# A change to a kernel

A Trainium2 kernel in raw Bass for eight cores. Each change is traced through the code before it is run; then its result is given, and at the end why.

## The inputs

From the reference program:

~~~python
kernel_name = 'mk_recurrent_d1_jaxref_1024_bf49bd'
def setup_inputs(seed: int = 0):
    np.random.seed(seed)
    _w = jnp.asarray
    def _L0_attn_setup():
        import jax, jax.numpy as jnp
        import numpy as np
        EPS = float(np.finfo(np.float32).eps)
        SEQ_LEN = 2048
        NUM_HEADS = 16
        DIM_EMB = 1024
        DIM_HEAD = DIM_EMB // NUM_HEADS
        DIM_K = DIM_EMB
        BATCH = 2
        def cosine_positional_encoding(seq_len, dim):
            idx = jnp.arange(seq_len, dtype=jnp.float32)
            scale = 1.0 / (10000.0 ** (jnp.arange(0, dim, 2, dtype=jnp.float32) / dim) + EPS)
            ang = idx[:, None] * scale[None, :]
            return jnp.stack([jnp.sin(ang), jnp.cos(ang)], axis=-1).reshape(seq_len, dim)
        key = jax.random.key(seed)
        ks = jax.random.split(key, 5)
        s = DIM_EMB ** (-0.5)
        return {'x': jax.random.normal(ks[0], (BATCH, SEQ_LEN, DIM_EMB), dtype=jnp.float32), 'Wq': jax.random.normal(ks[1], (DIM_EMB, DIM_EMB), dtype=jnp.float32) * s, 'Wk': jax.random.normal(ks[2], (DIM_EMB, DIM_EMB), dtype=jnp.float32) * s, 'Wv': jax.random.normal(ks[3], (DIM_EMB, DIM_EMB), dtype=jnp.float32) * s, 'Wo': jax.random.normal(ks[4], (DIM_EMB, DIM_EMB), dtype=jnp.float32) * s}
    _L0_attn_in = _L0_attn_setup()
    def _L0_ffn_setup():
        import jax, jax.numpy as jnp
        import numpy as np
        DIM = 1024
        HIDDEN = 3072
        SCALE = 1.0 / 127.0
        def _dequant(w_int, dtype):
            return w_int.astype(dtype) * jnp.asarray(SCALE, dtype)
        key = jax.random.key(seed)
        k_x, k_g, k_u, k_d = jax.random.split(key, 4)
        x = jax.random.normal(k_x, (4, 2048, DIM), dtype=jnp.float32)
        w_gate = jax.random.randint(k_g, (HIDDEN, DIM), -127, 128, dtype=jnp.int32)
        w_up = jax.random.randint(k_u, (HIDDEN, DIM), -127, 128, dtype=jnp.int32)
        w_down = jax.random.randint(k_d, (DIM, HIDDEN), -127, 128, dtype=jnp.int32)
        return {'x': x, 'w_gate': w_gate, 'w_up': w_up, 'w_down': w_down}
    _L0_ffn_in = _L0_ffn_setup()
    _d = {
        "L0_attn_x": _L0_attn_in["x"],
        "L0_attn_Wq": _L0_attn_in["Wq"],
        "L0_attn_Wk": _L0_attn_in["Wk"],
        "L0_attn_Wv": _L0_attn_in["Wv"],
        "L0_attn_Wo": _L0_attn_in["Wo"],
        "L0_ffn_w_gate": _L0_ffn_in["w_gate"],
        "L0_ffn_w_up": _L0_ffn_in["w_up"],
        "L0_ffn_w_down": _L0_ffn_in["w_down"],
    }
    _x0 = _d["L0_attn_x"]
    _d["L0_attn_x"] = jax.random.normal(jax.random.fold_in(jax.random.key(seed), 1), (4, 4096, 1024), dtype=_x0.dtype)
    del _x0
    return _d
~~~

## The kernel

This version passes the check below. Parts that the changes do not touch are left out, as marked.

~~~python
import math
import numpy as np
import ml_dtypes
from contextlib import ExitStack
import concourse.bass as bass
import concourse.mybir as mybir
from concourse.bass_utils import run_bass_kernel_spmd
F32 = mybir.dt.float32
BF16 = mybir.dt.bfloat16
I32 = mybir.dt.int32
AF = mybir.ActivationFunctionType
ALU = mybir.AluOpType
AX = mybir.AxisListType
NB, S, E, NP, HID = 4, 4096, 1024, 8, 3072
EC = E // 128
HC = HID // 128
OWN = S // 2
NT = S // 128
OT = OWN // 128
NJ = 4
SM = 1.0 / math.sqrt(E)
SCLAMP = 1280.0
CG = 0.25 / 127.0 ** 3
NCORES = 2 * NB
def core_rows(t):
    tiles = np.arange(NT)
    rows = (tiles[:, None] * 128 + np.arange(128)[None, :])
    return rows[t::2].reshape(-1), rows[1 - t::2].reshape(-1)
def pos_table():
    EPS = float(np.finfo(np.float32).eps)
# ... lines 31 to 36 left out
    pos = pos_table()
    def columns(w, n):
        return w.reshape(EC, 128, E // n, n).transpose(2, 1, 0, 3)
    def hidden(w):
        return w.reshape(HC, 128, EC, 128).transpose(0, 3, 2, 1)
# ... lines 42 to 44 left out
        wqk=np.ascontiguousarray(np.stack([columns(Wk, 128), columns(Wq, 128)], axis=2)
                                 ).reshape(NP, 128, 2 * E),
        wv=np.ascontiguousarray(columns(Wv, 256)).reshape(NP // 2, 128, 2 * E),
        wo=np.ascontiguousarray(Wo),
# ... lines 49 to 77 left out
STEP = [(p, j, i, pieces) for p in range(NP) for j in range(NJ)
        for i, pieces in enumerate(block_steps(j))]
LEN = [len(block_steps(j)) for j in range(NJ)]
PAIR = sum(LEN)
NSTEP = len(STEP)
NBATCH = NSTEP // 2
PB = PAIR // 2
def is_first(k):
    return STEP[k][2] == 0
def is_last(k):
    return STEP[k][2] == LEN[STEP[k][1]] - 1
def block_of(k):
    return NJ * STEP[k][0] + STEP[k][1]
def masks_of(k):
    return [x for x in STEP[k][3] if x[4] is not None]
MASKED_BY = np.cumsum([len(masks_of(k)) for k in range(NSTEP)]).tolist()
def pair_pieces(p, v_units):
    kq = [("k", p, g) for g in range(8)] + [("q", p, g) for g in range(NJ)]
    v_units = list(v_units)
    out, owed = [], None
    for i, u in enumerate(kq):
        out += [[(u, 0)], [(u, 1)]]
        if owed:
            out[-1].append((owed, None))
        owed = ("n", p, i // 4) if i % 4 == 3 else None
        if v_units:
            out.append([(v_units.pop(0), None)])
            if owed:
                out[-1].append((owed, None))
                owed = None
    if owed:
        out.append([(owed, None)])
    out.append([(u, None) for u in v_units[:1]] + [(("b", p, 0), None)])
    out += [[(u, None)] for u in v_units[1:]]
    return out
MORE = [3, 5, 11, 20, 22, 30]
LESS = [0, 7, 13, 17, 25, 29, 31, 33]
FIRST = pair_pieces(0, [("v", 0, c) for c in range(NT)])
FILL = [[] for _ in range(NBATCH)]
for _p in range(NP - 1):
    _v = [("v", _p // 2 + 1, c) for c in range(16 * (_p % 2), 16 * (_p % 2) + 16)] if _p < 6 else []
    _pieces = pair_pieces(_p + 1, _v)
    _slots = sorted(list(range(PB)) + MORE) if _v else [b for b in range(PB) if b not in LESS]
    for _b, _piece in zip(_slots, _pieces, strict=True):
        FILL[PB * _p + _b] += _piece
for _q, _at in ((0, 7), (1, 15), (2, 24)):
    for _e in range(EC if _q < 2 else EC - 3):
        FILL[PB * (NP - 1) + _at + _e].append((("o", _q, _e), None))
LATE = [(("o", 2, _e), None) for _e in range(EC - 3, EC)]
END = [(("o", 3, _e), None) for _e in range(EC)]
UNIT = {}
for _piece in FIRST + FILL + [LATE, END]:
    for _u, _half in _piece:
        if _half in (None, 1):
            UNIT[_u] = len(UNIT)
def kq_ready(p):
    return 1 + max(UNIT[("k", p, 7)], UNIT[("q", p, NJ - 1)])
def v_ready(p):
    return 1 + UNIT[("v", p // 2, NT - 1)]
GU = ([(0, 0), (1, 0)] + [(0, 1), (1, 1), (2, 0), (2, 1)]
      + [(0, 2), (1, 2), (2, 2), (3, 0), (3, 1), (3, 2)] + [(h, 3) for h in range(4)]
      + [(h, q) for h in range(4, HC) for q in range(4)])
GU_AT = {hq: u for u, hq in enumerate(GU)}
LN_OWN = {0: 1, 2: 2, 6: 3}
LN_AT = {g: 18 + 16 * (g - 4) for g in range(4, 8)}
def stats_after(u):
    return [4 * g + u - a for g, a in LN_AT.items() if 0 <= u - a < 4]
def norm_after(u):
    return [4 * g + u - a - 5 for g, a in LN_AT.items() if 0 <= u - a - 5 < 4]
def turn_after(u):
    return [4 * g + u - a - 6 for g, a in LN_AT.items() if 0 <= u - a - 6 < 4]
def build_program():
    nc = bass.Bass("TRN2", target_bir_lowering=False)
    d = {}
    for name, shape, dt in (
# ... lines 153 to 157 left out
        d[name] = nc.dram_tensor(name, shape, dt, kind="ExternalInput").ap()
    d["out_t"] = nc.dram_tensor("out_t", [E, OWN], F32, kind="ExternalOutput").ap()
    gsp = nc.dram_tensor("g_spill", [E, OWN], F32, kind="Internal").ap()
# ... lines 161 to 163 left out
    BASE = 16512
    XN, H = 0, 65536
    TA, WR, XR, NB_, SMALL = 163840, 172032, 188416, 204800, 208896
    def at(name, offset, shape, dt=BF16):
        return nc.alloc_sbuf_tensor_at(name, [128] + shape, dt, offset=BASE + offset)
    def halves(t, n):
        return t[:].rearrange("p (a b) -> p a b", a=n)
# ... lines 171 to 180 left out
    ao = halves(at("ao", H, [NP * OWN]), NP)
    kk = [at(f"kk{i}", H + 32768 + 8192 * i, [S]) for i in range(2)]
    qq = [at(f"qq{i}", H + 49152 + 4096 * i, [OWN]) for i in range(2)]
    ex = [at(f"ex{i}", H + 57344 + 2048 * i, [1024]) for i in range(4)]
    vv = [halves(at(f"vv{i}", a, [NT * 192]), NT)
          for i, a in enumerate((H + 65536, H + 77824, WR, H + 94208))]
    wv = [at(f"wv{i}", a, [2 * E]) for i, a in enumerate((WR + 12288, H + 90112))]
    pos = at("pos", XR, [S])
    avs = [at(f"avs{i}", XR + 8192 + 2048 * i, [512], F32) for i in range(2)]
    rs = at("rs", XR + 12288, [512], F32)
    sq = [at(f"sq{i}", a, [512]) for i, a in enumerate(
        (XR + 14336, XR + 15360, SMALL + 1376, SMALL + 2400))]
    wqk = at("wqk_s", NB_, [2 * E])
    wo = halves(at("wo_s", XN, [EC * E]), EC)
# ... lines 195 to 210 left out
    def x_tile(n):
        return xo[n] if n < OT else xr[n % 4]
    def xb_tile(n):
        return xb_own[n % 8] if n < OT else xb_oth[n % 2]
    def xn_group(g):
        return xn[g // 4][:, :, (g % 4) * 512:(g % 4 + 1) * 512]
    def xn_tile(n):
        return xn[n // OT][:, :, (n % OT) * 128:(n % OT + 1) * 128]
    with ExitStack() as top:
        e = top.enter_context
        def sem(name):
            return e(nc.semaphore(name))
        def sems(name, n):
            return [sem(f"{name}{i}") for i in range(n)]
        sc = [e(nc.psum_tensor(f"sc{i}", [128, 1024], F32)) for i in range(2)]
        av = [e(nc.psum_tensor(f"av{i}", [128, 512], F32)) for i in range(2)]
        pf = [e(nc.psum_tensor(f"pf{i}", [128, 512], F32)) for i in range(2)]
# ... lines 228 to 239 left out
        down_done, tanh2_done, g_done = sem("down_done"), sem("tanh2_done"), sem("g_done")
        g_spilled = sems("g_spilled", 2)
        pos_landed, wqk_landed, wv_landed = sem("pos_landed"), sem("wqk_landed"), sems("wv_landed", 2)
        ones_set, wo_landed = sem("ones_set"), sem("wo_landed")
        fill_full, fill_read, sq_done = sem("fill_full"), sem("fill_read"), sem("sq_done")
        spread_done, kall_done, bias_min = sem("spread_done"), sem("kall_done"), sem("bias_min")
        bias_ready = sem("bias_ready")
        sc_done, exp_done, masked, av_done = (sem("sc_done"), sem("exp_done"), sem("masked"),
                                              sem("av_done"))
        av_read, ln_done, rs_done, ao_done = (sem("av_read"), sem("ln_done"), sem("rs_done"),
                                              sem("ao_done"))
        g_landed, xt_landed = sems("g_landed", 8), sems("xt_landed", 8)
        gated, out_ready, out_stored = sem("gated"), sem("out_ready"), sems("out_stored", 8)
        def down_of(v):
            return gate[v % 3]
        def out_unit(i):
            q, ec = i // EC, i % EC
            return slice(ec * 128, (ec + 1) * 128), slice(q * 512, (q + 1) * 512)
        with nc.Block("all") as block:
            @block.sync
            def _(sync):
                sync.dma_start(out=ident[:], in_=d["ident"]).then_inc(ident_landed, 16)
                for n in range(NT):
                    if n >= OT + 4:
                        sync.wait_ge(xn_done, n - 3)
                    landed = x_landed[n] if n < OT else xr_landed[n % 4]
                    sync.dma_start(out=x_tile(n)[:], in_=x_rows[n]).then_inc(landed, 16)
                for v in range(4 * EC):
                    rows, cols = slice(v // 4 * 128, v // 4 * 128 + 128), slice(v % 4 * 512, v % 4 * 512 + 512)
                    sync.wait_ge(g_done, v + 1)
                    sync.dma_start(out=gsp[rows, cols], in_=ag[v % 2][:]).then_inc(g_spilled[v % 2], 16)
                def load(i):
                    rows, cols = out_unit(i)
                    sync.dma_start(out=gs[i % 8][:], in_=gsp[rows, cols]).then_inc(g_landed[i % 8], 16)
                    sync.dma_start(out=xs[i % 8][:], in_=d["x_t"][rows, cols]).then_inc(xt_landed[i % 8], 16)
                for par in range(2):
                    sync.wait_ge(g_spilled[par], 16 * 2 * EC)
                sync.wait_ge(fill_full, kq_ready(NP - 1))
                for i in range(8):
                    load(i)
                for i in range(4 * EC):
                    rows, cols = out_unit(i)
                    sync.wait_ge(out_ready, i + 1)
                    sync.dma_start(out=d["out_t"][rows, cols], in_=os_[i % 8][:]
                                   ).then_inc(out_stored[i % 8], 16)
                    if i + 8 < 4 * EC:
                        load(i + 8)
                for i in range(8):
                    sync.wait_ge(out_stored[i], 16 * EC // 2)
            @block.gpsimd
            def _(gpsimd):
                def hidden_done(hc):
                    gpsimd.wait_ge(up_done, 1 + max(GU_AT[hc, q] for q in range(4)))
                def scale_of(g, tile=None):
                    cols = slice(0, 4) if tile is None else slice(tile, tile + 1)
                    gpsimd.wait_ge(var_done, g + 4 if tile is None else tile + 1)
                    gpsimd.tensor_tensor(rstd[g % 2][:, cols], var[g % 2][:, cols], powers[:, cols], ALU.pow
                                         ).then_inc(rstd_done, 1)
                gpsimd.dma_start(out=wgu[0][:], in_=d["wgu"][0]).then_inc(wgu_landed[0], 16)
                gpsimd.memset(powers[:], -0.5).then_inc(powers_set, 1)
                gpsimd.wait_ge(powers_set, 1)
                for n in range(4):
                    scale_of(0, n)
                for hc in range(1, HC):
                    if hc >= 4:
                        hidden_done(hc - 4)
                    else:
                        gpsimd.wait_ge(x_landed[4 * hc - 1], 16)
                    gpsimd.dma_start(out=wgu[hc % 4][:], in_=d["wgu"][hc]).then_inc(wgu_landed[hc % 4], 16)
                    if hc < 4:
                        scale_of(hc)
                    if hc in (8, 12, 16, 20):
                        scale_of(hc // 4 + 2)
                    if hc == 21:
                        gpsimd.wait_ge(xn_done, NT)
                        gpsimd.dma_start(out=pos[:], in_=d["pos"]).then_inc(pos_landed, 16)
                        gpsimd.wait_ge(turn_done, NT)
                        gpsimd.dma_start(out=wqk[:], in_=d["wqk"][0]).then_inc(wqk_landed, 16)
                for ec in range(EC):
                    if ec < 2:
                        hidden_done(HC - 3 + ec)
                    else:
                        gpsimd.wait_ge(down_done, 4 * (ec - 1))
                    gpsimd.dma_start(out=wd[ec % 2][:], in_=d["wd"][ec]).then_inc(wd_landed[ec % 2], 16)
                    if ec == 1:
                        hidden_done(HC - 1)
                        gpsimd.dma_start(out=wv[0][:], in_=d["wv"][0]).then_inc(wv_landed[0], 16)
                gpsimd.wait_ge(down_done, 4 * EC)
                gpsimd.dma_start(out=wv[1][:], in_=d["wv"][1]).then_inc(wv_landed[1], 16)
                for i in range(4):
                    if i == 3:
                        for par in range(2):
                            gpsimd.wait_ge(g_spilled[par], 16 * 2 * EC)
                    gpsimd.memset(vv[i][:, :, 64:128], 1.0).then_inc(ones_set, 1)
                for p in range(1, NP):
                    gpsimd.wait_ge(fill_full, kq_ready(p - 1))
                    gpsimd.dma_start(out=wqk[:], in_=d["wqk"][p]).then_inc(wqk_landed, 16)
                    if p in (1, 3):
                        duo = (p + 3) // 2
                        gpsimd.wait_ge(fill_full, 1 + UNIT["v", duo - 2, NT - 1])
                        gpsimd.dma_start(out=wv[duo % 2][:], in_=d["wv"][duo]).then_inc(wv_landed[duo % 2], 16)
                gpsimd.wait_ge(fill_full, kq_ready(NP - 1))
                gpsimd.dma_start(out=wo, in_=wo_rows).then_inc(wo_landed, 16)
            @block.tensor
            def _(tensor):
# ... lines 345 to 376 left out
                for v in range(4 * EC):
# ... lines 378 to 384 left out
                    for hc in range(HC):
                        mm = tensor.matmul(down_of(v), wd[ec % 2][:, hc * 128:(hc + 1) * 128],
                                           h[:, hc, q * 512:(q + 1) * 512],
                                           start=(hc == 0), stop=(hc == HC - 1))
                    mm.then_inc(down_done, 1)
                def fill(unit, half):
                    n = UNIT[unit]
                    dst = pf[n % 2]
                    if half in (None, 0) and n >= 2:
                        tensor.wait_ge(fill_read, n - 1)
                    if unit[0] in ("k", "q"):
                        _, p, g = unit
                        if half == 0:
                            if n == 0:
                                tensor.wait_ge(turn_read, NT)
                            tensor.wait_ge(wqk_landed, 16 * (p + 1))
                        first = 0 if unit[0] == "k" else E
                        for ec in range(4 * half, 4 * half + 4):
                            mm = tensor.matmul(dst[:], wqk[:, first + ec * 128:first + (ec + 1) * 128],
                                               xn_group(g)[:, ec, :], start=(ec == 0), stop=(ec == EC - 1))
                        if half == 1:
                            mm.then_inc(fill_full, 1)
                    elif unit[0] == "v":
                        _, duo, c = unit
                        tensor.wait_ge(wv_landed[duo % 2], 16 * (duo // 2 + 1))
                        for ec in range(EC):
                            mm = tensor.matmul(dst[:, 0:256], xn_tile(c)[:, ec, :],
                                               wv[duo % 2][:, ec * 256:(ec + 1) * 256],
                                               start=(ec == 0), stop=(ec == EC - 1))
                        mm.then_inc(fill_full, 1)
                    elif unit[0] == "n":
                        _, p, i = unit
                        tensor.wait_ge(consts_landed, 48)
                        tensor.wait_ge(sq_done, 12 * p + 4 * i + 4)
                        for g in range(4):
                            mm = tensor.matmul(dst[32 * g:32 * g + 32, :], ones[:, 0:32], sq[g][:],
                                               start=True, stop=True)
                        mm.then_inc(fill_full, 1)
                    elif unit[0] == "b":
                        tensor.wait_ge(spread_done, unit[1] + 1)
                        tensor.matmul(dst[:, 0:12], ones[:], spread[:], start=True, stop=True
                                      ).then_inc(fill_full, 1)
                    else:
                        _, q, ec = unit
                        tensor.wait_ge(wo_landed, 16)
                        tensor.wait_ge(ao_done, NJ * (NP - 1) + q + 1)
                        for rc in range(NP):
                            mm = tensor.matmul(dst[:], wo[:, rc, ec * 128:(ec + 1) * 128],
                                               ao[:, rc, q * 512:(q + 1) * 512],
                                               start=(rc == 0), stop=(rc == NP - 1))
                        mm.then_inc(fill_full, 1)
                def scores(k):
                    p, j, i, pieces = STEP[k]
                    if i == 0 and j == 0:
                        tensor.wait_ge(fill_read, kq_ready(p))
                    if k >= 2:
                        tensor.wait_ge(exp_done, k - 1)
                    for slot, q0, w, c0, _ in pieces:
                        for hd in range(2):
                            mm = tensor.matmul(sc[k % 2][:, hd * 512 + c0:hd * 512 + c0 + w],
                                               kk[p % 2][hd * 64:(hd + 1) * 64, slot * 128:(slot + 1) * 128],
                                               qq[p % 2][hd * 64:(hd + 1) * 64,
                                                         j * 512 + q0:j * 512 + q0 + w],
                                               start=True, stop=True)
                    mm.then_inc(sc_done, 1)
                def values(k):
                    p, j, i, pieces = STEP[k]
                    if is_first(k):
                        if j == 0:
                            tensor.wait_ge(fill_read, v_ready(p))
                            tensor.wait_ge(ones_set, min(4, 2 * (p // 2) + 2))
                        if block_of(k) >= 1:
                            tensor.wait_ge(av_read, 2 * block_of(k))
                    tensor.wait_ge(exp_done, k + 1)
                    if masks_of(k):
                        tensor.wait_ge(masked, MASKED_BY[k])
                    for piece in pieces:
                        slot, q0, w, c0, _ = piece
                        for hd in range(2):
                            mm = tensor.matmul(av[hd][:, q0:q0 + w],
                                               vv[p % 4][:, slot, hd * 64:hd * 64 + 128],
                                               ex[k % 4][:, hd * 512 + c0:hd * 512 + c0 + w],
                                               start=is_first(k), stop=is_last(k) and piece is pieces[-1])
                    mm.then_inc(av_done, 1)
                for piece in FIRST:
                    for unit, half in piece:
                        fill(unit, half)
                for b in range(NBATCH):
                    scores(2 * b)
                    scores(2 * b + 1)
                    early = b >= 1 and is_last(2 * b - 2)
                    if early:
                        values(2 * b - 2)
                    for unit, half in FILL[b]:
                        fill(unit, half)
                    if b >= 1:
                        if not early:
                            values(2 * b - 2)
                        values(2 * b - 1)
                values(NSTEP - 2)
                values(NSTEP - 1)
                for unit, half in LATE + END:
                    fill(unit, half)
            @block.scalar
            def _(scalar):
                def turned_out(n):
                    scalar.wait_ge(turn_done, n + 1)
                    scalar.copy(xn_tile(n), turned[n % 2].rearrange("p (ec t) -> p ec t", ec=EC)
                                ).then_inc(turn_read, 1)
                scalar.wait_ge(x_landed[3], 16)
                scalar.dma_start(out=ones[:], in_=d["ones"]).then_inc(consts_landed, 16)
                scalar.dma_start(out=masks[:], in_=d["masks"]).then_inc(consts_landed, 16)
# ... lines 497 to 511 left out
                for v in range(4 * EC):
                    scalar.wait_ge(down_done, v + 1)
                    if v < 2:
                        scalar.wait_ge(silu_done, len(GU))
                    else:
                        scalar.wait_ge(g_done, v - 1)
                    scalar.activation(tg[v % 2][:], down_of(v), AF.Tanh, scale=CG).then_inc(tanh2_done, 1)
                def log_sum(blk, hd):
                    if hd == 0:
                        scalar.wait_ge(av_read, 2 * (blk + 1))
                        if blk >= 1:
                            scalar.wait_ge(ao_done, blk)
                        scalar.activation(rs[0:64, :], avs[0][64:128, :], AF.Ln).then_inc(ln_done, 1)
                    else:
                        scalar.activation(rs[64:128, :], avs[1][0:64, :], AF.Ln).then_inc(ln_done, 1)
                def reciprocal(blk):
                    scalar.wait_ge(ln_done, 2 * (blk + 1))
                    scalar.activation(rs[:], rs[:], AF.Exp, scale=-1.0).then_inc(rs_done, 1)
                for k in range(NSTEP):
                    p, j, i, _ = STEP[k]
                    if i == 0 and j == 0:
                        scalar.wait_ge(bias_ready, p + 1)
                    scalar.wait_ge(sc_done, k + 1)
                    if k >= 4:
                        scalar.wait_ge(av_done, k - 3)
# ... lines 537 to 551 left out
            def _(vector):
                def stats(n):
# ... lines 554 to 565 left out
                    if n < 4:
                        vector.wait_ge(stats_done, n + 1)
                        vector.tensor_scalar(var[g][:, i:i + 1], mv[g][:, 2 * i + 1:2 * i + 2], 1e-5, None,
                                             ALU.add).then_inc(var_done, 1)
                    elif i == 3:
                        vector.wait_ge(stats_done, n + 1)
                        vector.tensor_scalar(var[g][:], mv[g][:].rearrange("p (i two) -> p i two", two=2)[:, :, 1],
                                             1e-5, None, ALU.add).then_inc(var_done, 1)
                def normalise(n):
                    g, i = n // 4, n % 4
                    vector.wait_ge(rstd_done, n + 1 if g == 0 else g + 4)
                    if 8 <= n < OT:
                        vector.wait_ge(turn_done, n - 7)
# ... lines 579 to 583 left out
                def own_group(g):
                    for n in range(4 * g, 4 * g + 4):
                        stats(n)
                    for n in range(4 * g, 4 * g + 4):
                        normalise(n)
# ... lines 589 to 593 left out
                for u in range(len(GU)):
# ... lines 595 to 598 left out
                    vector.scalar_tensor_tensor(ag[u % 2][:], tg[u % 2][:], 1.0, gate[u % 3],
                                                ALU.add, ALU.mult).then_inc(silu_done, 1)
                    vector.wait_ge(up_done, u + 1)
                    vector.wait_ge(silu_done, u + 1)
                    vector.tensor_tensor(h[:, hc, q * 512:(q + 1) * 512], ag[u % 2][:], up[u % 3],
                                         ALU.mult).then_inc(h_done, 1)
                    for n in stats_after(u):
                        stats(n)
                    for n in norm_after(u):
                        normalise(n)
                for v in range(4 * EC):
                    vector.wait_ge(tanh2_done, v + 1)
                    if v >= 2:
                        vector.wait_ge(g_spilled[v % 2], 16 * (v // 2))
                    else:
                        vector.wait_ge(h_done, len(GU))
                    vector.scalar_tensor_tensor(ag[v % 2][:], tg[v % 2][:], 1.0, down_of(v),
                                                ALU.add, ALU.mult).then_inc(g_done, 1)
                def fill(unit):
                    n = UNIT[unit]
                    src = pf[n % 2]
                    if unit[0] in ("k", "q"):
                        kind, p, g = unit
                        dst = (kk if kind == "k" else qq)[p % 2][:, g * 512:(g + 1) * 512]
                        if n == 0:
                            vector.wait_ge(pos_landed, 16)
                        if p >= 2 and g == 0:
                            vector.wait_ge(sc_done, PAIR * (p - 1))
                        vector.wait_ge(fill_full, n + 1)
                        vector.tensor_tensor(dst, src[:], pos[:, g * 512:(g + 1) * 512], ALU.add
                                             ).then_inc(fill_read, 1)
                        vector.wait_ge(fill_read, n + 1)
                        if g % 4 == 0 and (kind, p, g) != ("k", 0, 0):
                            before = {"q": ("n", p, 1), "k": ("n", p, 0) if g else ("n", p - 1, 2)}[kind]
                            vector.wait_ge(fill_full, UNIT[before] + 1)
                        vector.tensor_tensor(sq[g % 4][:], dst, dst, ALU.mult).then_inc(sq_done, 1)
                    elif unit[0] == "v":
                        _, duo, c = unit
                        if c == 0 and duo >= 2:
                            vector.wait_ge(av_done, PAIR * 2 * (duo - 1))
                        if c == 0 and duo == 1:
                            for par in range(2):
                                vector.wait_ge(g_spilled[par], 16 * 2 * EC)
                        vector.wait_ge(fill_full, n + 1)
                        for i in range(2):
                            op = vector.tensor_copy(
                                vv[(2 * duo + i) % 4][:, c, :].rearrange("p (a b) -> p a b", a=3)[:, 0:3:2, :],
                                src[:, i * 128:(i + 1) * 128].rearrange("p (a b) -> p a b", a=2))
                        op.then_inc(fill_read, 1)
                    elif unit[0] == "n":
                        _, p, i = unit
                        vector.wait_ge(fill_full, n + 1)
                        vector.reduce_max(norm[:, i:i + 1], src[:], axis=AX.X).then_inc(fill_read, 1)
                        if i == 2:
                            vector.wait_ge(fill_read, n + 1)
                            for c in range(3):
                                op = vector.tensor_scalar(spread[:, 4 * c:4 * c + 4], sel[:], norm[:, c:c + 1],
                                                          None, ALU.mult)
                            op.then_inc(spread_done, 1)
                    elif unit[0] == "b":
                        p = unit[1]
                        vector.wait_ge(fill_full, n + 1)
                        vector.reduce_max(kall[:], src[:, 0:8], axis=AX.X).then_inc(kall_done, 1)
                        b = bias[:, NJ * p:NJ * (p + 1)]
                        vector.wait_ge(kall_done, p + 1)
                        vector.tensor_scalar(b, src[:, 8:12], kall[:, 0:1], 0.5, ALU.add, ALU.mult
                                             ).then_inc(fill_read, 1)
                        vector.wait_ge(fill_read, n + 1)
                        vector.tensor_scalar(b, b, SCLAMP, -SM, ALU.min, ALU.mult).then_inc(bias_min, 1)
                        vector.wait_ge(bias_min, p + 1)
                        vector.tensor_scalar(b, b, 12.0, None, ALU.add).then_inc(bias_ready, 1)
                    else:
                        _, q, ec = unit
                        i = EC * q + ec
                        vector.wait_ge(g_landed[i % 8], 16 * (i // 8 + 1))
                        vector.wait_ge(fill_full, n + 1)
                        if i >= 8:
                            vector.wait_ge(out_stored[i % 8], 16 * (i // 8))
                        vector.scalar_tensor_tensor(os_[i % 8][:], src[:], CG, gs[i % 8][:],
                                                    ALU.mult, ALU.mult).then_inc(fill_read, 1)
                        vector.wait_ge(xt_landed[i % 8], 16 * (i // 8 + 1))
                        vector.wait_ge(fill_read, n + 1)
                        vector.tensor_tensor(os_[i % 8][:], os_[i % 8][:], xs[i % 8][:], ALU.add
                                             ).then_inc(out_ready, 1)
                def mask(k):
                    for _, _, _, c0, m in masks_of(k):
                        part = ex[k % 4][:].rearrange("p (hd c) -> p hd c", hd=2)[:, :, c0:c0 + 128]
                        vector.wait_ge(exp_done, k + 1)
                        vector.tensor_tensor(part, part,
                                             masks[:, m * 128:(m + 1) * 128].unsqueeze(1).broadcast_to([128, 2, 128]),
                                             ALU.mult).then_inc(masked, 1)
                def block_out(blk, k):
                    vector.wait_ge(av_done, k + 1)
                    if blk >= 1:
                        vector.wait_ge(ao_done, blk)
                    for hd in range(2):
                        vector.tensor_copy(avs[hd][:], av[hd][:]).then_inc(av_read, 1)
                def block_scaled(blk):
                    p, j = blk // NJ, blk % NJ
                    vector.wait_ge(rs_done, blk + 1)
                    vector.wait_ge(av_read, 2 * (blk + 1))
                    for hd in range(2):
                        part = slice(hd * 64, (hd + 1) * 64)
                        op = vector.tensor_tensor(ao[part, p, j * 512:(j + 1) * 512], avs[hd][part, :],
                                                  rs[part, :], ALU.mult)
                    op.then_inc(ao_done, 1)
                vector.wait_ge(consts_landed, 48)
                for piece in FIRST:
                    for unit, half in piece:
                        if half != 0:
                            fill(unit)
                scaled = 0
                for b in range(NBATCH):
                    steps = [k for k in (2 * b - 2, 2 * b - 1) if k >= 0]
                    for k in steps:
                        mask(k)
                    for k in (2 * b - 8, 2 * b - 7):
                        if k >= 0 and is_last(k) and scaled <= block_of(k):
                            block_scaled(block_of(k))
                            scaled = block_of(k) + 1
                    for k in steps[:1]:
                        if is_last(k):
                            if scaled < block_of(k):
                                block_scaled(scaled)
                                scaled += 1
                            block_out(block_of(k), k)
                    for unit, half in FILL[b]:
                        if half != 0:
                            fill(unit)
                    for k in steps[1:]:
                        if is_last(k):
                            if scaled < block_of(k):
                                block_scaled(scaled)
                                scaled += 1
                            block_out(block_of(k), k)
                for k in (NSTEP - 2, NSTEP - 1):
                    mask(k)
                while scaled < NP * NJ - 1:
                    block_scaled(scaled)
                    scaled += 1
                block_out(NP * NJ - 1, NSTEP - 1)
                block_scaled(NP * NJ - 1)
                for unit, half in LATE + END:
                    fill(unit)
    return nc
def kernel(L0_attn_x, L0_attn_Wq, L0_attn_Wk, L0_attn_Wv, L0_attn_Wo,
           L0_ffn_w_gate, L0_ffn_w_up, L0_ffn_w_down):
    x = np.asarray(L0_attn_x, dtype=np.float32)
    maps, owns = host_inputs(
        x,
        np.asarray(L0_attn_Wq, np.float32), np.asarray(L0_attn_Wk, np.float32),
        np.asarray(L0_attn_Wv, np.float32), np.asarray(L0_attn_Wo, np.float32),
        np.asarray(L0_ffn_w_gate, np.int32), np.asarray(L0_ffn_w_up, np.int32),
        np.asarray(L0_ffn_w_down, np.int32))
    nc = build_program()
    res = run_bass_kernel_spmd(nc, maps, core_ids=list(range(NCORES)))
    out = np.empty((NB, S, E), np.float32)
    for c, (b, own) in enumerate(owns):
        out[b][own] = np.asarray(res.results[c]["out_t"], np.float32).T
    return out
~~~

## The check

Each version is built for the chip and then run in the instruction-level simulator with its race detector on. The run must end, and the outputs must be finite and agree with the reference within bounds. A version can fail by a data race, a semaphore race, a deadlock, NaN or inf, wrong values, a read of memory that it has not written, or a refusal by the build. The simulator fills memory that was never written with NaN and refuses most reads of bytes that still belong to an earlier tile. The race detector takes semaphore waits and drains, with what follows from them, as order. Queue order serves between TensorE's matmuls and transposes, except in the row-tile case below; on another engine it does not order a compute instruction's write after an earlier compute instruction's read, whatever the distance. It also counts as data races, when nothing orders them, two engines on one PSUM bank and 32-partition quadrant, reads included; two matmuls from different row tiles of one tiling mode into one bank and quadrant; and two Pool instructions in which different Q7 cores both read or both write the same 16 partitions, the cores being counted from each operand's start partition. A wait on an engine's compute instruction covers its earlier compute instructions. Most reads of SBUF or PSUM bytes last written under another tensor's name are refused, padding included.

## Change 1, to the kernel above

~~~diff
--- before.py
+++ after.py
@@ -110,25 +110,51 @@
     out.append([(u, None) for u in v_units[:1]] + [(("b", p, 0), None)])
     out += [[(u, None)] for u in v_units[1:]]
     return out
-MORE = [3, 5, 11, 20, 22, 30]
-LESS = [0, 7, 13, 17, 25, 29, 31, 33]
+def row_pieces(p, v_units):
+    out = []
+    v_sets = [(("v",) + v_units[0][1:2] + (v_units[i][2],), v_units[i + 1]) for i in range(0, len(v_units), 2)]
+    kq_sets = [(("k", p, g), ("k", p, g + 1)) for g in range(0, 8, 2)] + \
+              [(("q", p, g), ("q", p, g + 1)) for g in range(0, NJ, 2)]
+    for i, s in enumerate(kq_sets):
+        out += [[(s, ph)] for ph in range(4)]
+        if v_sets:
+            v = v_sets.pop(0)
+            out += [[(v, 0)], [(v, 1)]]
+        elif i % 2:
+            out.append([])
+        if i % 2:
+            out[-1].append((("n", p, i // 2), None))
+    rest = [[(v, ph)] for v in v_sets for ph in range(2)] or [[]]
+    rest[min(1, len(rest) - 1)].append((("b", p, 0), None))
+    return out + rest
+MORE = [1, 3, 10, 15, 20, 27]
+LESS = [7, 12, 22, 25, 31, 33]
 FIRST = pair_pieces(0, [("v", 0, c) for c in range(NT)])
 FILL = [[] for _ in range(NBATCH)]
 for _p in range(NP - 1):
     _v = [("v", _p // 2 + 1, c) for c in range(16 * (_p % 2), 16 * (_p % 2) + 16)] if _p < 6 else []
-    _pieces = pair_pieces(_p + 1, _v)
+    _pieces = row_pieces(_p + 1, _v)
     _slots = sorted(list(range(PB)) + MORE) if _v else [b for b in range(PB) if b not in LESS]
     for _b, _piece in zip(_slots, _pieces, strict=True):
         FILL[PB * _p + _b] += _piece
-for _q, _at in ((0, 7), (1, 15), (2, 24)):
-    for _e in range(EC if _q < 2 else EC - 3):
-        FILL[PB * (NP - 1) + _at + _e].append((("o", _q, _e), None))
-LATE = [(("o", 2, _e), None) for _e in range(EC - 3, EC)]
+for _q, _at, _n in ((0, 7, 4), (1, 15, 4), (2, 25, 2)):
+    for _i in range(2 * _n):
+        FILL[PB * (NP - 1) + _at + _i].append(((("o", _q, _i // 2 * 2), ("o", _q, _i // 2 * 2 + 1)), _i % 2))
+LATE = [(("o", 2, _e), None) for _e in range(4, EC)]
 END = [(("o", 3, _e), None) for _e in range(EC)]
-UNIT = {}
+def phases(s):
+    return 4 if s[0][0] in ("k", "q") else 2
+def is_set(unit):
+    return isinstance(unit[0], tuple)
+UNIT, HALF = {}, {}
 for _piece in FIRST + FILL + [LATE, END]:
     for _u, _half in _piece:
-        if _half in (None, 1):
+        if is_set(_u):
+            HALF.setdefault(_u, len(HALF) + 1)
+            if _half == phases(_u) - 1:
+                UNIT[_u[0]] = len(UNIT)
+                UNIT[_u[1]] = len(UNIT)
+        elif _half in (None, 1):
             UNIT[_u] = len(UNIT)
 def kq_ready(p):
     return 1 + max(UNIT[("k", p, 7)], UNIT[("q", p, NJ - 1)])
@@ -246,6 +272,7 @@
         bias_ready = sem("bias_ready")
         sc_done, exp_done, masked, av_done = (sem("sc_done"), sem("exp_done"), sem("masked"),
                                               sem("av_done"))
+        av_half, fill_half = sem("av_half"), sem("fill_half")
         av_read, ln_done, rs_done, ao_done = (sem("av_read"), sem("ln_done"), sem("rs_done"),
                                               sem("ao_done"))
         g_landed, xt_landed = sems("g_landed", 8), sems("xt_landed", 8)
@@ -433,6 +460,45 @@
                                                ao[:, rc, q * 512:(q + 1) * 512],
                                                start=(rc == 0), stop=(rc == NP - 1))
                         mm.then_inc(fill_full, 1)
+                def fill_set(pair, ph):
+                    ua, ub = pair
+                    n = UNIT[ua]
+                    swapped, part = divmod(ph, phases(pair) // 2)
+                    chunks = range(4 * part, 4 * part + 4) if phases(pair) == 4 else range(EC)
+                    if ph == 0:
+                        tensor.wait_ge(fill_read, n)
+                        if ua[0] in ("k", "q"):
+                            tensor.wait_ge(wqk_landed, 16 * (ua[1] + 1))
+                        elif ua[0] == "v":
+                            tensor.wait_ge(wv_landed[ua[1] % 2], 16 * (ua[1] // 2 + 1))
+                        else:
+                            tensor.wait_ge(wo_landed, 16)
+                            tensor.wait_ge(ao_done, NJ * (NP - 1) + ua[1] + 1)
+                    def half_of(unit, bank, c, rows):
+                        first, last = c == 0 and not swapped, c == EC - 1 and bool(swapped)
+                        if unit[0] in ("k", "q"):
+                            _, _, g = unit
+                            col = (0 if unit[0] == "k" else E) + c * 128
+                            return tensor.matmul(bank[:], wqk[rows, col:col + 128], xn_group(g)[rows, c, :],
+                                                 start=first, stop=last)
+                        if unit[0] == "v":
+                            _, duo, t = unit
+                            return tensor.matmul(bank[:, 0:256], xn_tile(t)[rows, c, :],
+                                                 wv[duo % 2][rows, c * 256:(c + 1) * 256], start=first, stop=last)
+                        _, q, ec = unit
+                        return tensor.matmul(bank[:], wo[rows, c, ec * 128:(ec + 1) * 128],
+                                             ao[rows, c, q * 512:(q + 1) * 512], start=first, stop=last)
+                    if ph == phases(pair) // 2:
+                        tensor.wait_ge(fill_half, HALF[pair])
+                    low, high = slice(0, 64), slice(64, 128)
+                    for c in chunks:
+                        ma = half_of(ua, pf[n % 2], c, high if swapped else low)
+                        mb = half_of(ub, pf[(n + 1) % 2], c, low if swapped else high)
+                    if ph == phases(pair) // 2 - 1:
+                        mb.then_inc(fill_half, 1)
+                    if ph == phases(pair) - 1:
+                        ma.then_inc(fill_full, 1)
+                        mb.then_inc(fill_full, 1)
                 def scores(k):
                     p, j, i, pieces = STEP[k]
                     if i == 0 and j == 0:
@@ -447,44 +513,106 @@
                                                          j * 512 + q0:j * 512 + q0 + w],
                                                start=True, stop=True)
                     mm.then_inc(sc_done, 1)
-                def values(k):
+                issued = [0, 0]
+                def values(k, swapped):
                     p, j, i, pieces = STEP[k]
-                    if is_first(k):
-                        if j == 0:
-                            tensor.wait_ge(fill_read, v_ready(p))
-                            tensor.wait_ge(ones_set, min(4, 2 * (p // 2) + 2))
-                        if block_of(k) >= 1:
-                            tensor.wait_ge(av_read, 2 * block_of(k))
-                    tensor.wait_ge(exp_done, k + 1)
-                    if masks_of(k):
-                        tensor.wait_ge(masked, MASKED_BY[k])
+                    if not swapped:
+                        if is_first(k):
+                            if j == 0:
+                                tensor.wait_ge(fill_read, v_ready(p))
+                                tensor.wait_ge(ones_set, min(4, 2 * (p // 2) + 2))
+                            if block_of(k) >= 1:
+                                tensor.wait_ge(av_read, 2 * block_of(k))
+                        if issued[1]:
+                            tensor.wait_ge(av_done, issued[1])
+                        tensor.wait_ge(exp_done, k + 1)
+                        if masks_of(k):
+                            tensor.wait_ge(masked, MASKED_BY[k])
+                    else:
+                        tensor.wait_ge(av_half, issued[0])
+                    issued[1 if swapped else 0] += 1
                     for piece in pieces:
                         slot, q0, w, c0, _ = piece
                         for hd in range(2):
+                            low = hd == (1 if swapped else 0)
+                            keys = slice(0, 64) if low else slice(64, 128)
                             mm = tensor.matmul(av[hd][:, q0:q0 + w],
-                                               vv[p % 4][:, slot, hd * 64:hd * 64 + 128],
-                                               ex[k % 4][:, hd * 512 + c0:hd * 512 + c0 + w],
-                                               start=is_first(k), stop=is_last(k) and piece is pieces[-1])
-                    mm.then_inc(av_done, 1)
+                                               vv[p % 4][keys, slot, hd * 64:hd * 64 + 128],
+                                               ex[k % 4][keys, hd * 512 + c0:hd * 512 + c0 + w],
+                                               start=is_first(k) and not swapped,
+                                               stop=swapped and is_last(k) and piece is pieces[-1])
+                    mm.then_inc(av_done if swapped else av_half, 1)
+                def fills(pieces):
+                    for unit, half in pieces:
+                        if is_set(unit):
+                            fill_set(unit, half)
+                        else:
+                            fill(unit, half)
                 for piece in FIRST:
-                    for unit, half in piece:
-                        fill(unit, half)
+                    fills(piece)
+                owed = []
                 for b in range(NBATCH):
+                    sets = [x for x in FILL[b] if is_set(x[0])]
+                    k0, k1 = 2 * b - 2, 2 * b - 1
                     scores(2 * b)
-                    scores(2 * b + 1)
-                    early = b >= 1 and is_last(2 * b - 2)
-                    if early:
-                        values(2 * b - 2)
-                    for unit, half in FILL[b]:
-                        fill(unit, half)
-                    if b >= 1:
-                        if not early:
-                            values(2 * b - 2)
-                        values(2 * b - 1)
-                values(NSTEP - 2)
-                values(NSTEP - 1)
-                for unit, half in LATE + END:
-                    fill(unit, half)
+                    if b == 0:
+                        scores(1)
+                        fills(FILL[b])
+                        continue
+                    if is_last(k0):
+                        for k in owed:
+                            values(k, True)
+                        if owed:
+                            scores(2 * b + 1)
+                        values(k0, False)
+                        if owed or len(sets) == 2:
+                            fills(sets[:1])
+                        else:
+                            scores(2 * b + 1)
+                        values(k0, True)
+                        if not owed and len(sets) == 2:
+                            scores(2 * b + 1)
+                        fills(sets[1:] if owed or len(sets) == 2 else sets)
+                        values(k1, False)
+                        owed = [k1]
+                    elif is_first(k0):
+                        fills(sets[:-1])
+                        for k in owed:
+                            values(k, True)
+                        scores(2 * b + 1)
+                        fills(sets[-1:])
+                        values(k0, False)
+                        values(k1, False)
+                        owed = [k0, k1]
+                    elif sets or owed:
+                        for k in owed:
+                            values(k, True)
+                        scores(2 * b + 1)
+                        fills(sets[:-1])
+                        values(k0, False)
+                        values(k1, False)
+                        fills(sets[-1:])
+                        owed = [k0, k1]
+                        if sets:
+                            values(k0, True)
+                            values(k1, True)
+                            owed = []
+                    else:
+                        values(k0, False)
+                        values(k1, False)
+                        scores(2 * b + 1)
+                        values(k0, True)
+                        values(k1, True)
+                    fills([x for x in FILL[b] if not is_set(x[0])])
+                for k in owed:
+                    values(k, True)
+                fills(LATE[:1])
+                values(NSTEP - 2, False)
+                values(NSTEP - 1, False)
+                fills(LATE[1:2])
+                values(NSTEP - 2, True)
+                values(NSTEP - 1, True)
+                fills(LATE[2:] + END)
             @block.scalar
             def _(scalar):
                 def turned_out(n):
@@ -614,24 +742,41 @@
                         vector.wait_ge(h_done, len(GU))
                     vector.scalar_tensor_tensor(ag[v % 2][:], tg[v % 2][:], 1.0, down_of(v),
                                                 ALU.add, ALU.mult).then_inc(g_done, 1)
+                def fill_sum(unit):
+                    n = UNIT[unit]
+                    kind, p, g = unit
+                    dst = (kk if kind == "k" else qq)[p % 2][:, g * 512:(g + 1) * 512]
+                    if n == 0:
+                        vector.wait_ge(pos_landed, 16)
+                    if p >= 2 and g == 0:
+                        vector.wait_ge(sc_done, PAIR * (p - 1))
+                    vector.wait_ge(fill_full, n + 1)
+                    vector.tensor_tensor(dst, pf[n % 2][:], pos[:, g * 512:(g + 1) * 512], ALU.add
+                                         ).then_inc(fill_read, 1)
+                def fill_square(unit):
+                    kind, p, g = unit
+                    dst = (kk if kind == "k" else qq)[p % 2][:, g * 512:(g + 1) * 512]
+                    vector.wait_ge(fill_read, UNIT[unit] + 1)
+                    if g % 4 == 0 and (kind, p, g) != ("k", 0, 0):
+                        before = {"q": ("n", p, 1), "k": ("n", p, 0) if g else ("n", p - 1, 2)}[kind]
+                        vector.wait_ge(fill_full, UNIT[before] + 1)
+                    vector.tensor_tensor(sq[g % 4][:], dst, dst, ALU.mult).then_inc(sq_done, 1)
                 def fill(unit):
+                    if is_set(unit):
+                        if unit[0][0] in ("k", "q"):
+                            fill_sum(unit[0])
+                            fill_sum(unit[1])
+                            fill_square(unit[0])
+                            fill_square(unit[1])
+                        else:
+                            fill(unit[0])
+                            fill(unit[1])
+                        return
                     n = UNIT[unit]
                     src = pf[n % 2]
                     if unit[0] in ("k", "q"):
-                        kind, p, g = unit
-                        dst = (kk if kind == "k" else qq)[p % 2][:, g * 512:(g + 1) * 512]
-                        if n == 0:
-                            vector.wait_ge(pos_landed, 16)
-                        if p >= 2 and g == 0:
-                            vector.wait_ge(sc_done, PAIR * (p - 1))
-                        vector.wait_ge(fill_full, n + 1)
-                        vector.tensor_tensor(dst, src[:], pos[:, g * 512:(g + 1) * 512], ALU.add
-                                             ).then_inc(fill_read, 1)
-                        vector.wait_ge(fill_read, n + 1)
-                        if g % 4 == 0 and (kind, p, g) != ("k", 0, 0):
-                            before = {"q": ("n", p, 1), "k": ("n", p, 0) if g else ("n", p - 1, 2)}[kind]
-                            vector.wait_ge(fill_full, UNIT[before] + 1)
-                        vector.tensor_tensor(sq[g % 4][:], dst, dst, ALU.mult).then_inc(sq_done, 1)
+                        fill_sum(unit)
+                        fill_square(unit)
                     elif unit[0] == "v":
                         _, duo, c = unit
                         if c == 0 and duo >= 2:
@@ -680,6 +825,10 @@
                         vector.wait_ge(fill_read, n + 1)
                         vector.tensor_tensor(os_[i % 8][:], os_[i % 8][:], xs[i % 8][:], ALU.add
                                              ).then_inc(out_ready, 1)
+                def fills(pieces):
+                    for unit, half in pieces:
+                        if half is None or half == (phases(unit) - 1 if is_set(unit) else 1):
+                            fill(unit)
                 def mask(k):
                     for _, _, _, c0, m in masks_of(k):
                         part = ex[k % 4][:].rearrange("p (hd c) -> p hd c", hd=2)[:, :, c0:c0 + 128]
@@ -704,9 +853,7 @@
                     op.then_inc(ao_done, 1)
                 vector.wait_ge(consts_landed, 48)
                 for piece in FIRST:
-                    for unit, half in piece:
-                        if half != 0:
-                            fill(unit)
+                    fills(piece)
                 scaled = 0
                 for b in range(NBATCH):
                     steps = [k for k in (2 * b - 2, 2 * b - 1) if k >= 0]
@@ -722,9 +869,7 @@
                                 block_scaled(scaled)
                                 scaled += 1
                             block_out(block_of(k), k)
-                    for unit, half in FILL[b]:
-                        if half != 0:
-                            fill(unit)
+                    fills(FILL[b])
                     for k in steps[1:]:
                         if is_last(k):
                             if scaled < block_of(k):
@@ -738,8 +883,7 @@
                     scaled += 1
                 block_out(NP * NJ - 1, NSTEP - 1)
                 block_scaled(NP * NJ - 1)
-                for unit, half in LATE + END:
-                    fill(unit)
+                fills(LATE + END)
     return nc
 def kernel(L0_attn_x, L0_attn_Wq, L0_attn_Wk, L0_attn_Wv, L0_attn_Wo,
            L0_ffn_w_gate, L0_ffn_w_up, L0_ffn_w_down):
~~~

### Trace

1. The diff, hunk by hunk.
- `row_pieces`, `MORE`, `LESS`: new cutting of the fill work into pairs of units with phases, and new batch slots.
- The `o` loop and `LATE`: output units 0-3 of q=2 become pairs; units 4-7 go to `LATE`.
- `phases`, `is_set`, `HALF`, `UNIT`: numbering of units and pairs.
- Semaphores `av_half`, `fill_half` are added.
- `fill_set`: 64-row matmuls into both `pf` banks.
- `values(k, swapped)`: 64-row matmuls into `av[0]`, `av[1]`.
- Tensor main loop and tail: new order of scores, values and fills, with `owed`.
- Vector: `fill_sum`, `fill_square`, set handling in `fill`, and `fills`.

2. Piece counts under `strict=True`. With 16 v units there are 8 v sets. Six kq sets give 6·(4+2)=36 pieces, and two v sets remain for 4 more, 40 in all. The old `pair_pieces` gave 24+12+1+3=40 against PB+6, so PB=34 and the new 34+6=40 agrees. Without v: 24+3+1=28, and 34−6=28. The zip closes.

3. Which pieces share a batch? Repeated slots 1, 3, 10, 15, 20, 27 take pieces (1,2), (4,5), (12,13), (18,19), (24,25), (32,33). Each couple lies inside one set. The `n` pieces 11, 23, 35 land alone in slots 9, 19, 29, and `b` (piece 37) in slot 31.
The tensor queue runs plain units after the sets of a batch (`fills([x for x in FILL[b] if not is_set(x[0])])`). Could a set numbered after an `n` wait for it in the same batch? No batch has an `n` ahead of a set, so issue order equals `UNIT` order.

4. Bank reuse in `fill_set`. Phase 0 has `tensor.wait_ge(fill_read, n)` with n=`UNIT[ua]`, so units 0..n−1 are read and both banks are free. Each unit increments `fill_read` once: k/q in `fill_sum`, v on its second copy, `n` on its reduce, `b` once, `o` once. A plain unit after a set waits `n - 1`, which covers the unit two back, the last in its bank.

5. Row tiles in one `pf` bank. Unswapped, `ua` uses rows 0-63 and `ub` rows 64-127, in different banks. Swapped, `ua` goes to rows 64-127 in the same bank that the low rows wrote. Is that ordered? The last `mb` of phase 1 (or 0) has `mb.then_inc(fill_half, 1)`, and phase 2 (or 1) begins with `tensor.wait_ge(fill_half, HALF[pair])`. `HALF` counts from 1 in first appearance, and sets never interleave; the first pair waits for 1, the second for 2. The check states that such a wait covers earlier instructions, so `ma` is covered too.

6. Accumulation. `first` is true only at c=0 unswapped, `last` at c=7 swapped. For a four-phase set the chunks are 0-3, 4-7, then 0-3, 4-7 swapped: each row half of each chunk once. Each bank sees one start; the Trainium skill's PSUM page says that start clears the bank's bits in the written quadrants, and M=128 touches all four. Later halves add.

7. Can `fill_full >= n+1` be met by `mb` before `ma`? They sit in different row tiles. The Trainium skill's TensorE page states that matmuls start and end in program order even when packed in row tiles, so `ma`'s increment comes first. The Vector reads `pf[n % 2]` after it, and `mb` writes the other bank.

8. `values`. Hd 0 writes `av[0]` from low keys unswapped, high keys swapped; hd 1 the reverse. Switching to swapped waits `av_half >= issued[0]`; switching back waits `av_done >= issued[1]`. Both counts are everything issued so far, so no two row tiles overlap in an `av` bank. Start is kept on the unswapped pass of a block's first step, as before, and the swapped pass adds. `block_steps` is left out; the pieces of a step are unchanged. `av_done` rises only on the swapped pass, so `ex` reuse (`av_done, k - 3`), `vv` reuse and `block_out` wait for both halves.

9. Main loop. The sum of `LEN` is 68, but the individual lengths are in left-out lines; the loop tests `is_last`/`is_first` itself. Batch 0: scores 0 and 1, then set phase 0. Batch 1: k0=0 is first, scores(2), phase 1, scores(3), phase 2, then values 0 and 1 unswapped; owed=[0,1]. Batch 2: scores(4), swap 0 and 1, scores(5), values 2 and 3, phase 3, swap 2 and 3, owed=[].
Does scores(2b) wait on an owed step? It needs exp of step 2b−2, which needs step 2b−6, swapped by batch b−1. scores(2b+1) needs step 2b−5, also swapped by batch b−1. Every path issues scores(2b+1), and in ascending order.

10. Block ends. If k0 ends a block: owed swaps, k0 both ways, then k1 unswapped waits `av_read`; Vector's `block_out` needs only k0 swapped and stands before its fills. A second set comes after `values(k0, True)`. If k1 ends a block and is owed, the next batch has k0 first: the owed swaps stand before `values(k0, False)`, and the earlier set's phase 0 needs only fills of batch b−1, which Vector does before `block_out(k1)`. The placement of `log_sum` among the scalar steps is in left-out lines; nothing printed shows a closed loop through it.

11. Vector. A k pair runs sum a, sum b, square a, square b; each square waits `fill_read, UNIT[unit] + 1`, covering its sum. `sq[0]` for k group 4 waits `("n", p, 0)`, piece 11, before the set ending at piece 15; q group 0 waits the `n` of piece 23, before its set's end at piece 27. `n` needs `sq_done` 12p+4i+4, fulfilled by two earlier sets. v for duo 2 starts at slot 3 of pair 2 and needs `av_done` 136, whose last step is swapped by batch 69.

12. Other loads. `wqk` and `wv` reloads wait `fill_full` past the last unit of the pair, `ub`, so earlier matmul reads are finished. Phase 0 keeps the waits for `wqk_landed`, `wv_landed`, `wo_landed` and `ao_done`; the dropped `turn_read` wait belongs to unit 0, still in `FIRST`. Operands are 64 partitions from 0 or 64, on both sides of each matmul, which is legal for row tiles.

13. Tail. `LATE[0]` waits `ao_done` 31, and Vector scales block 30 before its last `block_out`. `LATE[1]` waits only for units before `LATE[0]`, read in the batches. `LATE[2]` needs `LATE[0]` read, which follows `block_out(31)`; that needs `values(NSTEP - 1, True)`, issued before `LATE[2:]`. No cycle.

14. Weighing. No printed line gives a race, a cycle or a wrong sum. The riskiest new access is the swapped matmul into a bank that another row tile has just written; `tensor.wait_ge(fill_half, HALF[pair])` and `tensor.wait_ge(av_half, issued[0])` close it. The remaining doubt is the left-out scalar schedule and how two `fill_full` increments from different row tiles are judged. The forecast is a pass.

Verdict before the run: it passes the check (chance of passing: 80 in 100).

### Result

The version passed the check. It also gave the right result on a Trainium2 chip.

## Why change 1 passed

A near version failed with a data race:

~~~text
PsumBankConflict: PSUM bank conflict (core 0): PE WRITE(pf0) and the earlier PE WRITE(pf0) both use PSUM bank 6, partitions 0-31, and nothing orders them: the earlier instruction is PE instruction #2948 and engine PE is only synchronized with PE instructions through #2929. PSUM collision: two Tensor Engine matmuls from different row tiles (stationary operands at SBUF partitions 0 and 64, tiling mode 64x128) write the same PSUM bank quadrant (partitions 0-127 and 0-127) without ordering. The PE array runs different row tiles of one tiling mode concurrently; on trn2 this is NRT error 1004 (PSUM_COLLISION) at 4 or more fp32 columns per matmul and silently wrong sums at 1-2 columns.
[cut]
~~~

From that version to this one:

~~~diff
--- before.py
+++ after.py
@@ -147,8 +147,9 @@
 def is_set(unit):
     return isinstance(unit[0], tuple)
-UNIT = {}
+UNIT, HALF = {}, {}
 for _piece in FIRST + FILL + [LATE, END]:
     for _u, _half in _piece:
         if is_set(_u):
+            HALF.setdefault(_u, len(HALF) + 1)
             if _half == phases(_u) - 1:
                 UNIT[_u[0]] = len(UNIT)
@@ -272,4 +273,5 @@
         sc_done, exp_done, masked, av_done = (sem("sc_done"), sem("exp_done"), sem("masked"),
                                               sem("av_done"))
+        av_half, fill_half = sem("av_half"), sem("fill_half")
         av_read, ln_done, rs_done, ao_done = (sem("av_read"), sem("ln_done"), sem("rs_done"),
                                               sem("ao_done"))
@@ -487,8 +489,12 @@
                         return tensor.matmul(bank[:], wo[rows, c, ec * 128:(ec + 1) * 128],
                                              ao[rows, c, q * 512:(q + 1) * 512], start=first, stop=last)
+                    if ph == phases(pair) // 2:
+                        tensor.wait_ge(fill_half, HALF[pair])
                     low, high = slice(0, 64), slice(64, 128)
                     for c in chunks:
                         ma = half_of(ua, pf[n % 2], c, high if swapped else low)
                         mb = half_of(ub, pf[(n + 1) % 2], c, low if swapped else high)
+                    if ph == phases(pair) // 2 - 1:
+                        mb.then_inc(fill_half, 1)
                     if ph == phases(pair) - 1:
                         ma.then_inc(fill_full, 1)
@@ -508,4 +514,5 @@
                                                start=True, stop=True)
                     mm.then_inc(sc_done, 1)
+                issued = [0, 0]
                 def values(k, swapped):
                     p, j, i, pieces = STEP[k]
@@ -517,7 +524,12 @@
                             if block_of(k) >= 1:
                                 tensor.wait_ge(av_read, 2 * block_of(k))
+                        if issued[1]:
+                            tensor.wait_ge(av_done, issued[1])
                         tensor.wait_ge(exp_done, k + 1)
                         if masks_of(k):
                             tensor.wait_ge(masked, MASKED_BY[k])
+                    else:
+                        tensor.wait_ge(av_half, issued[0])
+                    issued[1 if swapped else 0] += 1
                     for piece in pieces:
                         slot, q0, w, c0, _ = piece
@@ -530,6 +542,5 @@
                                                start=is_first(k) and not swapped,
                                                stop=swapped and is_last(k) and piece is pieces[-1])
-                    if swapped:
-                        mm.then_inc(av_done, 1)
+                    mm.then_inc(av_done if swapped else av_half, 1)
                 def fills(pieces):
                     for unit, half in pieces:
~~~

The riskiest place is where a 64-row matmul writes a PSUM bank that the other row tile has just written. In `fill_set`, `ma` writes `pf[n % 2]` from partitions 0-63 in the unswapped phases and from 64-127 in the swapped ones. `values` does the same to `av[hd]`. The rule comes from the check and the Trainium skill's PSUM page: matmuls from different row tiles of one tiling mode may not use one bank and quadrant unordered, and queue order does not separate them.

Three added waits keep it right, one for `pf` and two for `av`, beside `tensor.wait_ge(fill_read, n)` between sets. `tensor.wait_ge(fill_half, HALF[pair])` precedes the first swapped phase, and the last unswapped `mb` supplies the count; by the check's rule that wait also covers the earlier `ma`. `tensor.wait_ge(av_half, issued[0])` and `tensor.wait_ge(av_done, issued[1])` order `av` in both directions.

The near version lacked these lines. Its message names two writes of `pf0` from row tiles at partitions 0 and 64, tiling mode 64x128, with PE synchronized only through #2929 while the earlier write was #2948. That is the missing `fill_half` wait. The lines for `av` differ in the same way, but the printed part of the message reports only `pf0`; whether `av` alone would have been reported is not run. This version also gave the right result on a chip.

The trace in hindsight. Steps 5 and 8 decided it: they found the row-tile hazard and closed it with the `fill_half`, `av_half` and `av_done` waits that the near version lacked. Recounted: 40 and 28 pieces fit `PB` = 34 with six `MORE` or six `LESS`; `HALF` starts at 1; `av_done` 136 is reached by batch 69, before slot 3 of pair 2 in batch 71.

Step 10 left the place of `log_sum` among the scalar steps open because those lines are left out, and step 14 left open how two `fill_full` increments from different row tiles are judged. The pass settles both for the check: no deadlock and no semaphore race were reported.

To carry over. When a full-row matmul is split into row halves that swap banks, check that a semaphore wait or an explicit drain, not queue order, separates the two row tiles in each shared PSUM bank, at every switch of direction.
